# A change to a kernel

A Trainium2 kernel in Tile. Each change is traced through the code before it is run; then its result is given, and at the end why.

## The inputs

From the reference program:

~~~python
kernel_name = 'mk_macaron_d2_jaxref_r8_38b5b1'
~~~

The reference program's inputs, by name, type and shape:

~~~text
L0_attn_x: float32 [8, 256, 128]
L0_attn_w_q: float32 [128, 128]
L0_attn_w_k: float32 [128, 128]
L0_attn_w_v: float32 [128, 128]
L0_attn_w_o: float32 [128, 128]
L0_ffn_W_in: float32 [128, 128]
L0_ffn_in_norm_w: float32 [128]
L0_ffn_Wr: float32 [8, 128]
L0_ffn_expert_bias: float32 [8]
L0_ffn_Wg: float32 [8, 512, 128]
L0_ffn_Wu: float32 [8, 512, 128]
L0_ffn_Wd: float32 [8, 128, 512]
L0_ffn_enorm_w: float32 [8, 128]
L0_ffn_out_norm_w: float32 [128]
L0_ffn_W_out: float32 [128, 128]
L1_attn_W_uv: float32 [128, 256]
L1_attn_W_o: float32 [128, 128]
L1_attn_rpe_in_w: float32 [1, 32]
L1_attn_rpe_hid_w: float32 [3, 32, 32]
L1_attn_rpe_ln_g: float32 [3, 32]
L1_attn_rpe_ln_b: float32 [3, 32]
L1_attn_rpe_out_w: float32 [32, 128]
L1_attn_decay_gamma: float32 [128]
L1_ffn_W_r: float32 [128, 128]
L1_ffn_W_k: float32 [128, 128]
L1_ffn_W_v: float32 [128, 128]
L1_ffn_mu_r: float32 [128]
L1_ffn_mu_k: float32 [128]
~~~

## The kernel

This version passes the check below. Parts that the changes do not touch are left out, as marked.

~~~python
from contextlib import ExitStack
from functools import partial
import concourse.bass as bass
import concourse.tile as tile
from concourse import mybir
from concourse.bass import ts
from concourse.masks import make_identity
from concourse._compat import with_exitstack
F32 = mybir.dt.float32
AF = mybir.ActivationFunctionType
ALU = mybir.AluOpType
AX = mybir.AxisListType
PSUM = bass.MemoryType.PSUM
P = 128
B, S, D = 8, 256, 128
NCH = 4
TPC = 4
CT = TPC * P
H, HD = 16, 8
E, DFF = 8, 512
NFC = DFF // P
FEAT, LAYERS = 32, 3
RMS_EPS = 1.1920928955078125e-07
LN_EPS = 1e-05
GAMMA_LOW = 0.99
BIG = 1e30
I32 = mybir.dt.int32
NTOK = B * S
ROW = D + 1
# ... lines 30 to 37 stand in the diff
def macaron_kernel(ctx: ExitStack, tc: tile.TileContext, a: dict, out: bass.AP):
    nc = tc.nc
    const = ctx.enter_context(tc.tile_pool(name="const", bufs=1))
    resid = ctx.enter_context(tc.tile_pool(name="resid", bufs=1))
    norm = ctx.enter_context(tc.tile_pool(name="norm", bufs=2))
    small = ctx.enter_context(tc.tile_pool(name="small", bufs=4))
    xntp = ctx.enter_context(tc.tile_pool(name="xntp", bufs=4))
    psum = ctx.enter_context(tc.tile_pool(name="psum", bufs=1, space=PSUM))
    turn = {"bank": 0, "pair": 0}
    def bank(name, tag=None):
        if tag is None:
            tag = ("sa", "sb", "px", "py", "pz")[turn["bank"] % 5]
            turn["bank"] += 1
        if tag[0] == "p":
            return bank_pair(name, tag)[:, 0, :]
        return psum.tile([P, 512], F32, tag=tag, name=name)
# ... lines 54 to 57 left out
        return psum.tile([P, 2, 512], F32, tag=tag, name=name)
    ident = const.tile([P, P], F32, tag="ident", name="ident")
    make_identity(nc, ident)
    ln_eps = const.tile([P, 1], F32, tag="ln_eps", name="ln_eps")
    nc.gpsimd.memset(ln_eps, LN_EPS)
    mhalf = const.tile([P, 1], F32, tag="mhalf", name="mhalf")
    nc.gpsimd.memset(mhalf, -0.5)
    rms_eps = const.tile([P, 1], F32, tag="rms_eps", name="rms_eps")
    nc.gpsimd.memset(rms_eps, RMS_EPS)
    x_src = a["x"].rearrange("b (i p) c -> p (b i) c", p=P)
    out_dst = out.rearrange("b (i p) c -> p (b i) c", p=P)
    xs = [resid.tile([P, TPC, D], F32, tag=f"x{c}", name=f"x{c}") for c in range(NCH)]
    def load_x(c):
        nc.sync.dma_start(xs[c], x_src[:, ts(c, TPC), :])
    def pack(name, widths, rows=P):
        t = const.tile([rows, sum(widths)], F32, tag=name, name=name)
        nc.sync.dma_start(t, a[name])
        cuts, o = [], 0
        for w in widths:
            cuts.append(t[:, o : o + w])
# ... lines 78 to 101 stand in the diff
    )
    rpe_g = rpe_g.rearrange("p (l f) -> p l f", l=LAYERS)
    rpe_b = rpe_b.rearrange("p (l f) -> p l f", l=LAYERS)
    rpe_hid, rpe_out = pack("pack4", [LAYERS * FEAT, D], rows=FEAT)
    rpe_hid = rpe_hid.rearrange("p (l f) -> p l f", l=LAYERS)
    wq_t, wk_t, wv_t, wo_t, decay, dft, idft, rw_r, rw_k, rw_v, mu_r, mu_k, w_uv, w_go = pack(
        "pack5", [D, D, D, D, D, 2 * 512, 4 * S, D, D, D, 1, 1, 2 * D, D]
    )
    dft = dft.rearrange("p (i f) -> p i f", i=2)
    idft = idft.rearrange("p (q m) -> p q m", q=4)
    om_r = const.tile([P, 1], F32, tag="om_r", name="om_r")
    om_k = const.tile([P, 1], F32, tag="om_k", name="om_k")
    def fold_mu():
        for dst, src in ((om_r, mu_r), (om_k, mu_k)):
            nc.vector.tensor_scalar(dst, src, -1.0, 1.0, ALU.mult, ALU.add)
    def transpose_tiles(src, name):
        pt = bank(name)
        for t in range(TPC):
            nc.tensor.transpose(pt[:, ts(t, P)], src[:, t, :], ident)
        return pt
    def bc_last(ap, n):
        return ap.unsqueeze(len(ap.shape)).to_broadcast([*ap.shape, n])
    def layernorm_t(c, name):
        x = xs[c]
        mean = small.tile([P, TPC], F32, tag="mean", name=f"mean_{name}")
        nc.vector.tensor_reduce(mean, x, AX.X, ALU.add)
        nc.vector.tensor_scalar(mean, mean, 1.0 / D, None, ALU.mult)
        xn = norm.tile([P, TPC, D], F32, tag="xn", name=f"xn_{name}")
        nc.vector.tensor_sub(xn, x, bc_last(mean, D))
        rs = small.tile([P, TPC], F32, tag="lnrs", name=f"lnrs_{name}")
        inv_rms(xn, rs, f"ln_{name}", ln_eps)
        nc.vector.tensor_mul(xn, xn, bc_last(rs, D))
        pt = transpose_tiles(xn, f"pxn_{name}")
        xt = xntp.tile([P, CT], F32, tag="xnt", name=f"xnt_{name}")
        nc.scalar.copy(xt, pt)
        return xt
    def inv_rms(src, dst, name, eps=rms_eps):
        n = src.shape[1]
        sq = norm.tile([P, n, D], F32, tag="sq", name=f"sq_{name}")
        nc.scalar.activation(sq, src, AF.Square)
        nc.vector.tensor_reduce(dst, sq, AX.X, ALU.add)
        nc.scalar.activation(dst, dst, AF.Sqrt, bias=eps, scale=1.0 / D)
        nc.vector.reciprocal(dst, dst)
    def project(xt, w, name):
        pp = bank(name).rearrange("p (t d) -> p t d", t=TPC)
        for t in range(TPC):
            nc.tensor.matmul(pp[:, t, :], xt[:, ts(t, P)], w, start=True, stop=True)
        return pp
    def add_to_x(c, pp, factor):
        nc.vector.scalar_tensor_tensor(xs[c], pp, factor, xs[c], ALU.mult, ALU.add)
    tf = const.tile([P, 4, D], F32, tag="tf", name="tf")
    filt = const.tile([P, 2, D], F32, tag="filt", name="filt")
    rpe = ctx.enter_context(tc.tile_pool(name="rpe", bufs=2))
    def filter_pieces():
        st = {}
        def first():
            st["h"] = rpe.tile([P, 2, FEAT], F32, tag="h", name="rpe_h0")
            for i in range(2):
                nc.scalar.activation(st["h"][:, i, :], rpe_in, AF.Silu, scale=idx_col[:, i : i + 1])
        def normed(l):
            h = st["h"]
            bs = rpe.tile([P, 2, 6], F32, tag="st", name=f"rpe_st{l}")
# ... lines 164 to 172 left out
        def scaled(l):
# ... lines 174 to 179 left out
            row = [P, 2, FEAT]
# ... lines 181 to 183 left out
        def turned(name):
            src = st["hn"]
            pt = bank(f"prpe_{name}", "sa")[0:FEAT, 0:S]
            for i in range(2):
                nc.tensor.transpose(pt[:, ts(i, P)], src[:, i, :], ident)
            st["ht"] = rpe.tile([FEAT, S], F32, tag="ht", name=f"rpe_ht_{name}")
            nc.vector.tensor_copy(st["ht"], pt)
        def hidden(l):
            ph = bank(f"prh{l}", "sa")[:, 0 : 2 * FEAT].rearrange("p (i f) -> p i f", i=2)
            for i in range(2):
                nc.tensor.matmul(ph[:, i, :], st["ht"][:, ts(i, P)], rpe_hid[:, l, :], start=True, stop=True)
            st["h"] = rpe.tile([P, 2, FEAT], F32, tag="h", name=f"rpe_h{l + 1}")
            nc.scalar.activation(st["h"], ph, AF.Silu)
            st["hn"] = st["h"]
        def last():
            pp = bank("prt", "sa")[:, 0 : 2 * D].rearrange("p (i d) -> p i d", i=2)
            for i in range(2):
                nc.tensor.matmul(pp[:, i, :], st["ht"][:, ts(i, P)], rpe_out, start=True, stop=True)
            nc.vector.tensor_copy(filt, pp)
        pieces = [first]
        for l in range(LAYERS):
            pieces += [
                partial(normed, l),
                partial(scaled, l),
                partial(turned, f"n{l}"),
                partial(hidden, l),
            ]
        return pieces + [partial(turned, "out"), last]
    def decay_pieces():
        st = {}
        def base_():
            st["lg"] = rpe.tile([P, D], F32, tag="lg", name="lg")
            nc.scalar.activation(st["lg"], decay, AF.Tanh, scale=0.5)
            half = 0.5 * (1.0 - GAMMA_LOW)
            nc.vector.tensor_scalar(st["lg"], st["lg"], half, GAMMA_LOW + half, ALU.mult, ALU.add)
        def power():
            nc.scalar.activation(st["lg"], st["lg"], AF.Ln)
            dec = rpe.tile([P, 2, D], F32, tag="dec", name="dec")
            for i in range(2):
                nc.scalar.activation(dec[:, i, :], st["lg"], AF.Exp, scale=idx_col[:, i : i + 1])
            nc.vector.tensor_mul(filt, filt, dec)
        def transform():
            pf = bank("ptf", "sa").rearrange("p (q d) -> p q d", q=4)
            for q in range(4):
                for i in range(2):
                    nc.tensor.matmul(
                        pf[:, q, :], dft[:, i, ts(q, P)], filt[:, i, :], start=(i == 0), stop=(i == 1)
# ... lines 231 to 233 left out
    win_r = const.tile([P, D + E], F32, tag="win_r", name="win_r")
    wmean = const.tile([P, 1], F32, tag="wmean", name="wmean")
    nc.vector.tensor_reduce(wmean, win, AX.X, ALU.add)
    nc.vector.tensor_scalar(wmean, wmean, 1.0 / D, None, ALU.mult)
    nc.vector.tensor_scalar(win, win, wmean, None, ALU.subtract)
    wrn = const.tile([P, E], F32, tag="wrn", name="wrn")
    nc.vector.tensor_scalar(wrn, wr_t, inw, None, ALU.mult)
    pwr = bank("pwr", "sa")[:, 0 : D + E]
    nc.tensor.transpose(pwr[:, 0:D], win, ident)
    nc.tensor.matmul(pwr[:, D : D + E], win, wrn, start=True, stop=True)
    nc.scalar.copy(win_r, pwr)
    wout_o = const.tile([P, D], F32, tag="wout_o", name="wout_o")
    def fold_out():
        nc.vector.tensor_scalar(wout_o, wout_t, onw, 0.5, ALU.mult, ALU.mult)
    thr = tabc[:, 0 : E * E].rearrange("p (e j) -> p e j", e=E)
    upto = tabc[:, E * E : 2 * E * E].rearrange("p (e f) -> p e f", e=E)
    o = 2 * E * E
# ... lines 251 to 257 stand in the diff
    def dispatch(f, c, mp):
        n = f"f{f}_{c}"
        st = {}
        def turned():
            x = xs[c]
            pt = bank(f"pxt_{n}", "sa")
            for t in range(TPC):
                nc.tensor.transpose(pt[:, ts(t, P)], x[:, t, :], ident)
            st["xt"] = xntp.tile([P, CT], F32, tag="xnt", name=f"xnt_{n}")
            nc.scalar.copy(st["xt"], pt)
            st["u"] = mp.tile([P, TPC, D + E], F32, tag="u", name=f"u_{n}")
            st["ss"] = small.tile([P, TPC], F32, tag="ss", name=f"ss_{n}")
        def measured():
            x = xs[c]
            bs = small.tile([P, TPC, 6], F32, tag="ast", name=f"ast_{n}")
            mv = small.tile([P, TPC, 2], F32, tag="amv", name=f"amv_{n}")
# ... lines 274 to 277 left out
            st["z"] = small.tile([P, TPC], F32, tag="z", name=f"z_{n}")
            nc.vector.tensor_scalar(st["z"], mv[:, :, 1], RMS_EPS, RMS_EPS * LN_EPS, ALU.mult, ALU.add)
        def product(i):
            pp = bank(f"pin_{n}_{i}", "sa" if f else None)[:, 0 : 2 * (D + E)]
            pp = pp.rearrange("p (j d) -> p j d", j=2)
            for j in range(2):
                nc.tensor.matmul(
                    pp[:, j, :], st["xt"][:, ts(2 * i + j, P)], win_r, start=True, stop=True
                )
            u = st["u"][:, 2 * i : 2 * i + 2]
            nc.scalar.copy(u, pp)
            sq = norm.tile([P, 2, D], F32, tag="sq", name=f"sqin_{n}_{i}")
            for j in range(2):
                t = 2 * i + j
                nc.scalar.activation(
                    sq[:, j], u[:, j, 0:D], AF.Square, accum_out=st["ss"][:, t : t + 1]
                )
        def normed():
            ri = small.tile([P, TPC], F32, tag="ri", name=f"ri_{n}")
            nc.vector.scalar_tensor_tensor(ri, st["ss"], 1.0 / D, st["z"], ALU.mult, ALU.add)
# ... lines 298 to 311 stand in the diff
                st["lb"] = small.tile(sh, F32, tag="lb", name=f"lb_{n}")
                nc.vector.tensor_add(st["lb"], st["lg"], eb.unsqueeze(1).to_broadcast(sh))
                st["one"] = small.tile([P, TPC, 2, E], F32, tag="one", name=f"one_{n}")
            lb, one = st["lb"], st["one"]
            mx = small.tile([P, TPC], F32, tag=f"mx{k}", name=f"mx{k}_{n}")
            nc.vector.tensor_reduce(mx, lb, AX.X, ALU.max)
            eq = small.tile(sh, F32, tag=f"eq{k}", name=f"eq{k}_{n}")
            nc.vector.tensor_tensor(eq, lb, bc_last(mx, E), ALU.is_equal)
            nc.vector.tensor_mul(eq, eq, order.unsqueeze(1).to_broadcast(sh))
            nc.vector.tensor_reduce(mx, eq, AX.X, ALU.max)
            nc.vector.tensor_tensor(one[:, :, k, :], eq, bc_last(mx, E), ALU.is_equal)
            if k == 0:
                nc.vector.scalar_tensor_tensor(lb, one[:, :, 0, :], -BIG, lb, ALU.mult, ALU.add)
# ... lines 325 to 333 stand in the diff
                nc.tensor.matmul(
                    pr[:, t + 1 :, :],
                    ones,
                    mask[:, t : t + 1, :].to_broadcast([P, TPC - 1 - t, E]),
                    start=False,
# ... lines 339 to 381 stand in the diff
        cum = t_([P, E], "cum")
        nc.vector.tensor_reduce(cum, over, AX.X, ALU.add)
        sh = [P, NT, E]
        le = t_(sh, "le")
# ... lines 386 to 416 stand in the diff
        nc.vector.tensor_reduce(mx, lsel, AX.X, ALU.max)
        nc.vector.tensor_sub(g, lsel, bc_last(mx, 2))
        nc.scalar.activation(g, g, AF.Exp)
        nc.vector.tensor_reduce(mx, g, AX.X, ALU.add)
# ... lines 421 to 444 stand in the diff
            n = f"f{f}_{t}"
            pg = bank_pair(f"pg_{n}").rearrange("p i (k t) -> p (i k) t", k=2)
            for k in range(NFC):
                nc.tensor.matmul(pg[:, k, :], w[t][:, ts(k, P)], ht[t], start=True, stop=True)
            sg = mp.tile([P, NFC, TT], F32, tag="sg", name=f"sg_{n}", bufs=1)
            nc.scalar.activation(sg, pg, AF.Silu)
            return sg
        def up(t, sg):
            n = f"f{f}_{t}"
            pu = bank_pair(f"pu_{n}").rearrange("p i (k t) -> p (i k) t", k=2)
# ... lines 455 to 458 left out
            hg[t] = mp.tile([P, NFC, TT], F32, tag="hg", name=f"hg_{n}", bufs=2)
            nc.vector.tensor_mul(hg[t], pu, sg)
        def down(t):
            n = f"f{f}_{t}"
            py = bank(f"py_{n}", "sb")[:, 0 : 2 * D].rearrange("p (s d) -> p s d", s=2)
            for s in range(2):
                for k in range(NFC):
                    nc.tensor.matmul(
                        py[:, s, :],
                        hg[t][:, k, ts(s, P)],
                        w[t][:, 2 * DFF + k * D : 2 * DFF + k * D + D],
                        start=(k == 0),
                        stop=(k == NFC - 1),
                    )
            yrow = mp.tile([P, 2, ROW], F32, tag="yrow", name=f"yrow_{n}", bufs=2)
            sq = mp.tile([P, 2, D], F32, tag="ysq", name=f"ysq_{n}", bufs=2)
            for s in range(2):
                nc.scalar.activation(sq[:, s], py[:, s], AF.Square, accum_out=yrow[:, s, D : D + 1])
# ... lines 477 to 489 stand in the diff
                    oob_is_err=False,
                )
                tc.declare_no_dep(ins.ins, group=f"y2{f}", reason="rows of their own")
                tc.add_to_no_dep_group(f"y2{f}", ins.ins)
        for t in range(3):
            fetch_weights(t)
        for t in range(3):
            fetch_rows(t)
        turn_rows(0)
        for t in range(NT):
            sg = gate(t)
            if t + 1 < NT:
                turn_rows(t + 1)
            up(t, sg)
            if t < len(pieces):
                pieces[t]()
            if t > 0:
                down(t - 1)
            if t + 3 < NT:
                fetch_rows(t + 3)
                fetch_weights(t + 3)
        down(NT - 1)
    def combine(f, c, gates, y2, mp):
        n = f"f{f}_{c}"
        st = {}
        def fetch():
            st["y"] = mp.tile([P, 2, TPC, ROW], F32, tag="y", name=f"y_{n}", bufs=2)
            for k in range(2):
                r = k * NTOK + c * CT
                nc.sync.dma_start(st["y"][:, k], y2[r : r + CT, :].rearrange("(t p) c -> p t c", p=P))
        def sums():
            y = st["y"]
            st["cf"] = small.tile([P, 2, TPC], F32, tag="cf", name=f"cf_{n}")
            nc.vector.tensor_scalar(st["cf"], y[:, :, :, D], 1.0 / D, RMS_EPS, ALU.mult, ALU.add)
            half = mhalf.unsqueeze(2).to_broadcast([P, 2, TPC])
            nc.gpsimd.tensor_tensor(st["cf"], st["cf"], half, ALU.pow)
        def added():
            y, cf = st["y"], st["cf"]
            nc.vector.tensor_mul(cf, cf, gates[:, ts(c, TPC), :].rearrange("p t k -> p k t"))
            acc = norm.tile([P, TPC, D], F32, tag="acc", name=f"acc_{n}")
            for t in range(TPC):
                nc.vector.tensor_scalar(acc[:, t], y[:, 0, t, 0:D], cf[:, 0, t : t + 1], None, ALU.mult)
            for t in range(TPC):
                nc.vector.scalar_tensor_tensor(
                    acc[:, t], y[:, 1, t, 0:D], cf[:, 1, t : t + 1], acc[:, t], ALU.mult, ALU.add
                )
            st["acc"] = acc
        def turned():
            acc = st["acc"]
            pt = bank(f"pan_{n}", "sa")
            for t in range(TPC):
                nc.tensor.transpose(pt[:, ts(t, P)], acc[:, t, :], ident)
            st["at"] = norm.tile([P, CT], F32, tag="at", name=f"at_{n}")
            nc.scalar.copy(st["at"], pt)
            st["ss"] = small.tile([P, TPC], F32, tag="ss", name=f"oss_{n}")
            sq = norm.tile([P, TPC, D], F32, tag="sq", name=f"osq_{n}")
            for t in range(TPC):
                nc.scalar.activation(sq[:, t], acc[:, t], AF.Square, accum_out=st["ss"][:, t : t + 1])
        def produced():
            ri = small.tile([P, TPC], F32, tag="ri", name=f"ori_{n}")
            nc.vector.tensor_scalar(ri, st["ss"], 1.0 / D, RMS_EPS, ALU.mult, ALU.add)
            nc.gpsimd.tensor_tensor(ri, ri, mhalf.to_broadcast([P, TPC]), ALU.pow)
            pp = bank(f"pout_{n}", "sb" if f else "sa").rearrange("p (t d) -> p t d", t=TPC)
            for t in range(TPC):
                nc.tensor.matmul(pp[:, t, :], st["at"][:, ts(t, P)], wout_o, start=True, stop=True)
            st["ri"], st["pp"] = ri, pp
        def update():
            x = xs[c]
            for t in range(TPC):
                nc.vector.scalar_tensor_tensor(
                    x[:, t], st["pp"][:, t], st["ri"][:, t : t + 1], x[:, t], ALU.mult, ALU.add
                )
        return fetch, sums, added, turned, produced, update
    def stagger(chunks, lag):
        n = len(chunks[0])
        for s in range(lag * (len(chunks) - 1) + n):
            for c, stages in enumerate(chunks):
                if 0 <= s - lag * c < n:
# ... lines 568 to 575 stand in the diff
    vs = [const.tile([P, TPC, H, 32], F32, tag=f"v{i}", name=f"v{i}") for i in range(2)]
    ms = [const.tile([P, 2, H, 32], F32, tag=f"m{i}", name=f"m{i}") for i in range(2)]
    def constant_pieces():
        def lanes(t):
            tc.keep_in_program_order(nc.gpsimd.memset(t, 0.0))
            for gp in range(2):
                col = (HD + 1) * gp + HD
                ones_col = t[:, :, ts(gp, H // 2), col : col + 1]
                tc.keep_in_program_order(nc.gpsimd.memset(ones_col, 1.0))
        def clear(t):
            tc.keep_in_program_order(nc.gpsimd.memset(t, 0.0))
        def ones_row(t):
            row = onehot.unsqueeze(2).to_broadcast([P, 4, CT])
            tc.keep_in_program_order(nc.gpsimd.tensor_copy(t, row))
# ... lines 590 to 594 left out
    def attention(mixing, leaving):
        scale = HD**-0.5
        with tc.tile_pool(name="at2", bufs=2, reuse_waits="tile") as a2:
            lns, normed, flat, qkc, osbs, ccs, cts, ess, tops = ({} for _ in range(9))
            def norm_sums(c):
                x = xs[c]
                st = small.tile([P, TPC, 6], F32, tag="ast", name=f"ast_{c}")
                mv = small.tile([P, TPC, 2], F32, tag="amv", name=f"amv_{c}")
# ... lines 603 to 606 left out
                rs = small.tile([P, TPC], F32, tag="ars", name=f"ars_{c}")
                nc.vector.tensor_scalar(rs, mv[:, :, 1], LN_EPS, None, ALU.add)
                nc.gpsimd.tensor_tensor(rs, rs, mhalf.to_broadcast([P, TPC]), ALU.pow)
                lns[c] = mv, rs
            def norm_rows(c):
                mv, rs = lns[c]
                xn = norm.tile([P, TPC, D], F32, tag="xn", name=f"xn_a_{c}")
                for t in range(TPC):
                    nc.vector.tensor_scalar(
                        xn[:, t, :], xs[c][:, t, :], mv[:, t, 0:1], rs[:, t : t + 1], ALU.subtract, ALU.mult
                    )
                normed[c] = xn
            def turn_rows(c):
                pt = bank(f"pxn_a_{c}", "sa")
                for t in range(TPC):
                    nc.tensor.transpose(pt[:, ts(t, P)], normed[c][:, t, :], ident)
                xt = xntp.tile([P, CT], F32, tag="xnt", name=f"xnt_a_{c}")
                nc.scalar.copy(xt, pt)
                flat[c] = xt
            def to_heads(c, i):
                pp = bank(f"pqk_{c}_{i}", "sa")
                nc.tensor.matmul(pp, (wq_t, wk_t)[i], flat[c], start=True, stop=True)
                if i == 0:
                    qkc[c] = a2.tile([P, 2, CT], F32, tag="qkc", name=f"qkc_{c}")
                nc.scalar.copy(qkc[c][:, i], pp)
                if i == 1:
                    there = tc.dram_tile([P, 2, CT], F32, name=f"heads{c}")
# ... lines 634 to 637 left out
            def values(c):
                pv = bank(f"pv_{c}", "sa").rearrange("p (t d) -> p t d", t=TPC)
# ... lines 640 to 645 left out
            def turn_back(b):
                pt = bank(f"pot_{b}", "sa")
# ... lines 648 to 650 left out
                pt = pt.rearrange("p (n e) -> p n e", e=32)
                pt = pt[:, :, 0 : 2 * (HD + 1)].rearrange("p n (k d) -> p n k d", k=2)
# ... lines 653 to 656 left out
            def turn_heads(b):
                pc = bank(f"pcc_{b}", "sa")[:, 0:S]
                for i in range(2):
                    rows = ccs[b][:, ts(i, H // 2)].rearrange("p n k d -> p (n k d)")
# ... lines 661 to 705 left out
            def top(s, jp, sc):
# ... lines 707 to 709 left out
                nc.vector.tensor_reduce(m, sc, AX.X, ALU.max, negate=True)
            def turn_top(s):
                b, g, c, col = place(s)
                pt = bank_pair(f"pmt_{s}", "py")[:, 0, 0:S]
                for i in range(2):
                    nc.tensor.transpose(
                        pt[:, ts(i, P)],
                        ms[b % 2][:, i, ts(g, 4), :].rearrange("p h d -> p (h d)"),
                        ident,
                    )
                qa = a2.tile([P, S], F32, tag="qa", name=f"qa_{s}")
                nc.vector.tensor_add(qa, pt, qs[c][:, g, col : col + S])
                tops[s] = qa
            def power(s, jp, sc):
                es = a2.tile([P, 2, 2, S], F32, tag="es", name=f"es_{s}_{jp}", bufs=4)
                nc.scalar.activation(es, sc, AF.Exp, scale=scale)
                ess[s, jp] = es
            def average(s):
                b, g, c, _ = place(s)
                if g == 0:
                    average.po = bank(f"po_{b}", "sb").rearrange("p (g s) -> p g s", g=2)
# ... lines 731 to 742 left out
                    nc.scalar.copy(osbs[b], average.po)
            last = 4 * B
            first, second = ({s: [] for s in range(last + 8)} for _ in range(2))
            def at(s, one, two, *more):
                first[s] += [one] if one else []
                second[s] += [p for p in (two, *more) if p]
            for c in range(NCH):
                o = 8 * c
                b = 2 * c
                at(o + 6, partial(turn_back, b), partial(turn_heads, b))
# ... lines 753 to 759 stand in the diff
                    at(o + 15, None, half1)
# ... lines 761 to 777 stand in the diff
                    if c:
                        at(o - 2, None, None, sums)
                        at(o - 1, None, None, added)
                    else:
                        at(o, sums, added)
                    k = o if c else 1
                    at(k, turned, produced, update, partial(norm_sums, n))
                    at(k + 1, None, partial(norm_rows, n), partial(turn_rows, n))
                    at(o + 3, None, partial(to_heads, n, 0))
                    at(o + 4, partial(to_heads, n, 1), None)
                    at(o + 5, partial(values, n), None)
            decays = decay_pieces()
            at(2, None, None, decays[0])
            at(3, None, None, decays[1])
            at(5, None, None, decays[2])
# ... lines 793 to 829 left out
    def channel_mix(f, store=False):
        with tc.tile_pool(name=f"cm{f}", bufs=2) as cp:
            xts = [layernorm_t(c, f"c{f}_{c}") for c in range(NCH)]
            for c in range(NCH):
# ... lines 834 to 836 left out
                for name, mu, om in (("r", mu_r, om_r), ("k", mu_k, om_k)):
                    xm = cp.tile([P, 2, S], F32, tag=f"x{name}", name=f"x{name}_{n}")
                    nc.gpsimd.tensor_scalar(xm, xt, mu, None, ALU.mult)
                    nc.vector.scalar_tensor_tensor(
                        xm[:, :, 1:S], xt[:, :, 0 : S - 1], om, xm[:, :, 1:S], ALU.mult, ALU.add
                    )
                    mixed.append(xm.rearrange("p b s -> p (b s)"))
                pr = project(mixed[0], rw_r, f"pr_{n}")
# ... lines 845 to 856 left out
    def gated_conv():
        with tc.tile_pool(name="gc", bufs=2) as gp:
# ... lines 859 to 873 left out
            for hb in range(2):
                prod = gp.tile([P, 4, 4, D], F32, tag="prod", name=f"prod_{hb}")
                for k in range(2):
                    pf = bank_pair(f"pvf_{hb}_{k}")
                    for part in range(2):
                        for i in range(2):
                            nc.tensor.matmul(
                                pf[:, part, :],
                                dft[:, i, ts(2 * part + k, P)],
# ... lines 883 to 887 left out
                    sh = [P, 4, D]
                    tr = tf[:, k : k + 1, :].to_broadcast(sh)
                    ti = tf[:, 2 + k : 3 + k, :].to_broadcast(sh)
                    tmp = [gp.tile(sh, F32, tag=f"tmp{i}", name=f"tmp{i}_{hb}_{k}") for i in range(4)]
# ... lines 892 to 897 left out
                for cc in range(2):
                    c = 2 * hb + cc
                    po = bank(f"pgo_{c}")
                    for b in range(2):
                        for q in range(4):
                            nc.tensor.matmul(
                                po[:, ts(b, S)],
# ... lines 905 to 909 left out
                    uo = gp.tile([P, CT], F32, tag="uo", name=f"uo_{c}")
# ... lines 911 to 913 left out
    def both(*pieces):
        def run():
            for piece in pieces:
                piece()
        return run
    def combined(f, gates, y2, gp):
        chunks = [combine(f, c, gates, y2, gp) for c in range(NCH)]
# ... lines 921 to 923 left out
        return [(sums, both(rest[0], fetch), *rest[1:]) for fetch, (_, sums, *rest) in zip(ahead, chunks)]
    EN = mybir.EngineType
    y2s = [tc.dram_tile([2 * NTOK, ROW], F32, name=f"y2{f}") for f in range(2)]
    with tc.manual_schedule(engines={EN.PE, EN.DVE, EN.Activation, EN.SP}):
        with tc.tile_pool(name="rows0", bufs=2) as gp:
            stagger([dispatch(0, c, gp) for c in range(NCH)], 4)
            early, idle = filter_pieces(), [fold_out, fold_mu, *constant_pieces()]
            idle += [lambda: None] * (len(early) - len(idle))
            gates = run_experts(0, y2s[0], gp, [both(*two) for two in zip(early, idle)])
            mixed = combined(0, gates, y2s[0], gp)
            attention(mixed, [dispatch(1, c, gp) for c in range(NCH)])
            gates = run_experts(1, y2s[1], gp, [])
            stagger(combined(1, gates, y2s[1], gp), 2)
    channel_mix(0)
    gated_conv()
    channel_mix(1, store=True)
def _constants():
    import numpy as np
    t = np.arange(S)[:, None]
    angle = np.pi * ((2 * np.arange(S)[None, :] + 1) * t % 1024) / 512.0
    dft = np.concatenate([np.cos(angle), -np.sin(angle)], axis=1)
# ... lines 945 to 951 stand in the diff
            np.tile(TT * np.arange(E), E),
            (e[None, :] <= e[:, None]).reshape(-1),
            np.repeat(t, E),
            np.tile(e, NT),
            t,
        ]
    )
    onehot = np.zeros((P, 1))
# ... lines 960 to 969 stand in the diff
        "idx_col": np.concatenate([p, p + P], axis=1),
        "onehot": onehot,
    }
def kernel(**inputs):
    import numpy as np
    import concourse.bacc as bacc
    from concourse.bass_utils import run_bass_kernel_spmd
    i = {k: np.asarray(v) for k, v in inputs.items()}
    wd = i["L0_ffn_Wd"].reshape(E, D, NFC, P)
    c = _constants()
    def heads(w):
        return w.reshape(4, 4, HD, D).transpose(3, 1, 0, 2).reshape(D, D)
    def rows(v):
        return np.tile(v.reshape(1, -1), (P, 1))
    def side_by_side(*arrays):
        return np.concatenate([v.astype(np.float32) for v in arrays], axis=1)
    def col(v):
        return v.reshape(P, 1)
    laid = {
        "x": i["L0_attn_x"],
        "pack1": side_by_side(
            i["L0_ffn_W_in"],
            i["L0_ffn_Wr"].T,
            col(i["L0_ffn_in_norm_w"]),
            rows(i["L0_ffn_expert_bias"]),
            c["tri"],
            c["slot"],
# ... lines 997 to 1002 stand in the diff
            c["idx_col"],
            c["onehot"],
            rows(i["L1_attn_rpe_in_w"]),
            rows(i["L1_attn_rpe_ln_g"]),
            rows(i["L1_attn_rpe_ln_b"]),
            col(i["L0_ffn_out_norm_w"]),
            i["L0_ffn_W_out"].T,
        ),
        "pack4": side_by_side(
            i["L1_attn_rpe_hid_w"].transpose(1, 0, 2).reshape(FEAT, -1), i["L1_attn_rpe_out_w"]
        ),
        "pack5": side_by_side(
            heads(i["L0_attn_w_q"]),
            heads(i["L0_attn_w_k"]),
            i["L0_attn_w_v"].reshape(2, 2, 4, HD, D).transpose(4, 1, 0, 2, 3).reshape(D, D),
            i["L0_attn_w_o"].reshape(D, 2, 2, 4, HD).transpose(1, 3, 2, 4, 0).reshape(D, D),
            rows(i["L1_attn_decay_gamma"]),
            c["dft"],
            c["idft"],
            i["L1_ffn_W_r"].T,
            i["L1_ffn_W_k"].T,
            i["L1_ffn_W_v"].T,
# ... lines 1025 to 1029 left out
        "wall": np.concatenate(
            [
                i["L0_ffn_Wg"].transpose(0, 2, 1),
                i["L0_ffn_Wu"].transpose(0, 2, 1),
                wd.transpose(0, 3, 2, 1).reshape(E, P, DFF),
                np.broadcast_to(i["L0_ffn_enorm_w"][:, None, :], (E, P, D)),
            ],
            axis=2,
# ... lines 1038 to 1041 left out
    for name, v in laid.items():
        v = np.ascontiguousarray(v)
# ... lines 1044 to 1051 left out
~~~

## The check

Each version is built for the chip and then run in the instruction-level simulator with its race detector on. The run must end, and the outputs must be finite and agree with the reference within bounds. A version can fail by a data race, a semaphore race, a deadlock, NaN or inf, wrong values, a read of memory that it has not written, or a refusal by the build. The simulator fills memory that was never written with NaN and refuses most reads of bytes that still belong to an earlier tile. Tile gives a tile its slot at its first write; tiles of one tag take their slots in the order in which the code first writes them, while other ready work may be reordered; a deadlock over slots is found when the kernel is built.

## Change 1, to the kernel above

~~~diff
--- before.py
+++ after.py
@@ -30,8 +30,6 @@
 TT = 256
 NT = (2 * NTOK + E * (TT - 1)) // TT
 REGION = NTOK
-HS_ROWS = E * REGION + TT + 1
-FILL = 4
 FAR = 1 << 20
 WALL = 3 * DFF + D
 @with_exitstack
@@ -78,24 +76,16 @@
             o += w
         return cuts
     load_x(0)
-    win, wr_t, inw, eb, tri, slot, base, order, tokid = pack(
-        "pack1", [D, E, 1, E, P, 2, E, E, NCH * TPC * 2]
+    win, wr_t, inw, eb, tri, slot, base, order, tokid, iota = pack(
+        "pack1", [D, E, 1, E, P, 2, E, E, NCH * TPC * 2, P]
     )
-    tokid = tokid.rearrange("p (t k) -> p t k", k=2).bitcast(I32)
+    tokid = tokid.rearrange("p (t k) -> p t k", k=2)
     for c in range(1, NCH):
         load_x(c)
     ones = const.tile([P, P], F32, tag="ones", name="ones")
     nc.vector.memset(ones, 1.0)
-    zero = const.tile([P, FILL * ROW], F32, tag="zero", name="zero")
-    nc.vector.memset(zero, 0.0)
     warm = const.tile([P, 1], F32, tag="warm", name="warm")
     nc.scalar.activation(warm, rms_eps, AF.Sqrt)
-    hs = tc.dram_tile([HS_ROWS, ROW], F32, name="hs")
-    region = hs[1 : 1 + E * REGION, :].rearrange("(e r) w -> e r w", e=E)
-    region = region[:, 0 : 4 * TT, :].rearrange("e (p r) w -> e p (r w)", p=P // E)
-    for e in range(E):
-        some = zero[ts(e, P // E), :].unsqueeze(1).to_broadcast([P // E, 16, FILL * ROW])
-        nc.sync.dma_start(region[e].rearrange("p (i w) -> p i w", i=16), some)
     (tabc,) = pack("pack2", [2 * E * E + 2 * NT * E + NT])
     idx_col, onehot, rpe_in, rpe_g, rpe_b, onw, wout_t = pack(
         "pack3", [2, 1, FEAT, LAYERS * FEAT, LAYERS * FEAT, 1, D]
@@ -251,7 +241,8 @@
     tof = tabc[:, o : o + NT * E].rearrange("p (t e) -> p t e", t=NT)
     eof = tabc[:, o + NT * E : o + 2 * NT * E].rearrange("p (t e) -> p t e", t=NT)
     tid = tabc[:, o + 2 * NT * E :]
-    hrows = [const.tile([P, TPC, 2, ROW], F32, tag=f"hrow{c}", name=f"hrow{c}") for c in range(NCH)]
+    h = tc.dram_tile([NTOK, D], F32, name="h")
+    held = const.tile([P, P], F32, tag="held", name="held")
     lsel = const.tile([P, NCH * TPC, 2], F32, tag="lsel", name="lsel")
     macc = const.tile([P, NCH + 1, E], F32, tag="macc", name="macc")
     nc.vector.memset(macc[:, 0, :], 0.0)
@@ -298,14 +289,15 @@
             if f == 0:
                 nc.scalar.activation(ri, ri, AF.Sqrt)
                 nc.vector.reciprocal(ri, ri)
-                nc.vector.tensor_copy(hrows[c][:, :, :, D].bitcast(I32), tokid[:, ts(c, TPC)])
             else:
                 nc.gpsimd.tensor_tensor(ri, ri, mhalf.to_broadcast([P, TPC]), ALU.pow)
             st["lg"] = small.tile([P, TPC, E], F32, tag="lg", name=f"lg_{n}")
             nc.vector.tensor_mul(st["lg"], st["u"][:, :, D : D + E], bc_last(ri, E))
+            st["h"] = norm.tile([P, TPC, D], F32, tag="hrow", name=f"hrow_{n}")
             for t in range(TPC):
-                u = st["u"][:, t, 0:D].unsqueeze(1).to_broadcast([P, 2, D])
-                nc.scalar.activation(hrows[c][:, t, :, 0:D], u, AF.Copy, scale=ri[:, t : t + 1])
+                nc.scalar.activation(
+                    st["h"][:, t], st["u"][:, t, 0:D], AF.Copy, scale=ri[:, t : t + 1]
+                )
         def choice(k):
             sh = [P, TPC, E]
             if k == 0:
@@ -325,9 +317,8 @@
             else:
                 st["mask"] = small.tile(sh, F32, tag="mask", name=f"mask_{n}")
                 nc.vector.tensor_add(st["mask"], one[:, :, 0, :], one[:, :, 1, :])
-        def places():
-            sh, sh2 = [P, TPC, E], [P, TPC, 2, E]
-            one, mask = st["one"], st["mask"]
+        def ranks():
+            mask = st["mask"]
             pr = bank(f"prank_{n}", "sa" if f else "sb")[:, 0 : TPC * E].rearrange("p (t e) -> p t e", t=TPC)
             nc.tensor.matmul(pr, tri, mask, start=True, stop=False)
             for t in range(TPC - 1):
@@ -339,43 +330,64 @@
                     stop=False,
                 )
             nc.tensor.matmul(
-                pr, ones, macc[:, c : c + 1, :].to_broadcast(sh), start=False, stop=True
+                pr, ones, macc[:, c : c + 1, :].to_broadcast([P, TPC, E]), start=False, stop=True
             )
+            st["pr"] = pr
+            nc.sync.dma_start(h[ts(c, CT), :].rearrange("(t p) d -> p t d", p=P), st["h"])
             cnt = small.tile([P, E], F32, tag="cnt", name=f"cnt_{n}")
             nc.vector.tensor_reduce(cnt, mask.rearrange("p t e -> p e t"), AX.X, ALU.add)
             nc.vector.tensor_add(macc[:, c + 1, :], macc[:, c, :], cnt)
+        def places():
+            sh, sh2 = [P, TPC, E], [P, TPC, 2, E]
+            one = st["one"]
+            at = small.tile(sh, F32, tag="at_row", name=f"at_row_{n}")
+            nc.vector.tensor_add(at, st["pr"], base.unsqueeze(1).to_broadcast(sh))
             both = small.tile(sh2, F32, tag="both", name=f"both_{n}")
-            nc.vector.tensor_mul(both, st["lg"].unsqueeze(2).to_broadcast(sh2), one)
-            nc.vector.tensor_reduce(lsel[:, ts(c, TPC), :], both, AX.X, ALU.add)
-            at = small.tile(sh, F32, tag="at_row", name=f"at_row_{n}")
-            nc.vector.tensor_add(at, pr, base.unsqueeze(1).to_broadcast(sh))
             nc.vector.tensor_mul(both, at.unsqueeze(2).to_broadcast(sh2), one)
             pos = small.tile([P, TPC, 2], F32, tag="pos", name=f"pos_{n}")
             nc.vector.tensor_reduce(pos, both, AX.X, ALU.add)
-            st["posi"] = small.tile([P, TPC, 2], I32, tag="posi", name=f"posi_{n}")
-            nc.vector.tensor_copy(st["posi"], pos)
+            posi = small.tile([P, TPC, 2], I32, tag="posi", name=f"posi_{n}")
+            nc.vector.tensor_copy(posi, pos)
+            cut = small.tile([P, 2, TPC, 2], I32, tag="cut", name=f"cut_{n}")
+            nc.vector.tensor_scalar(cut[:, 0], posi, 7, None, ALU.logical_shift_right)
+            nc.vector.tensor_scalar(cut[:, 1], posi, P - 1, None, ALU.bitwise_and)
+            st["cut"] = small.tile([P, 2, TPC, 2], F32, tag="cutf", name=f"cutf_{n}")
+            nc.vector.tensor_copy(st["cut"], cut)
+            nc.vector.tensor_mul(both, st["lg"].unsqueeze(2).to_broadcast(sh2), one)
+            nc.vector.tensor_reduce(lsel[:, ts(c, TPC), :], both, AX.X, ALU.add)
         def rows():
-            for t in range(TPC):
-                for k in range(2):
-                    ins = nc.gpsimd.indirect_dma_start(
-                        out=hs,
-                        out_offset=bass.IndirectOffsetOnAxis(ap=st["posi"][:, t, k : k + 1], axis=0),
-                        in_=hrows[c][:, t, k, :],
-                        in_offset=None,
-                    )
-                    tc.declare_no_dep(ins.ins, group=f"hs{f}", reason="rows of their own")
-                    tc.add_to_no_dep_group(f"hs{f}", ins.ins)
+            blocks = norm.tile([P, 2 * TPC, P], F32, tag="blocks", name=f"blocks_{n}", bufs=1)
+            inside = norm.tile([P, 2 * TPC, P], F32, tag="inside", name=f"inside_{n}", bufs=1)
+            ph = bank(f"pheld_{n}", "sa" if f else "sb")[:, 0:P]
+            for i in range(2 * TPC):
+                t, k = divmod(i, 2)
+                nc.vector.tensor_scalar(
+                    blocks[:, i], iota, st["cut"][:, 0, t, k : k + 1], None, ALU.is_equal
+                )
+                nc.vector.tensor_scalar(
+                    inside[:, i],
+                    iota,
+                    st["cut"][:, 1, t, k : k + 1],
+                    tokid[:, c * TPC + t, k : k + 1],
+                    ALU.is_equal,
+                    ALU.mult,
+                )
+                nc.tensor.matmul(
+                    ph, blocks[:, i], inside[:, i], start=(i == 0), stop=(i == 2 * TPC - 1)
+                )
+            if c == 0:
+                nc.vector.tensor_copy(held, ph)
+            else:
+                nc.vector.tensor_add(held, ph, held)
         halves, choices = ([partial(p, i) for i in range(2)] for p in (product, choice))
-        return turned, *halves, measured, normed, *choices, places, rows
+        return turned, *halves, measured, normed, *choices, ranks, places, rows
     def table(f, mp):
         def t_(shape, name, dt=F32):
             return mp.tile(shape, dt, tag=f"tab_{name}", name=f"tab_{name}_{f}", bufs=1)
         pc = bank(f"pcnt_{f}", "sb")[:, 0:E]
         nc.tensor.matmul(pc, ones, macc[:, NCH, :], start=True, stop=True)
-        cnt = t_([P, E], "cnt")
-        nc.vector.tensor_copy(cnt, pc)
         over = t_([P, E, E], "over")
-        nc.vector.tensor_tensor(over, bc_last(cnt, E), thr, ALU.is_gt)
+        nc.vector.tensor_tensor(over, bc_last(pc, E), thr, ALU.is_gt)
         nt = t_([P, E], "nt")
         nc.vector.tensor_reduce(nt, over, AX.X, ALU.add)
         nc.vector.tensor_mul(over, nt.unsqueeze(1).to_broadcast([P, E, E]), upto)
@@ -386,31 +398,25 @@
         nc.vector.tensor_tensor(le, cum.unsqueeze(1).to_broadcast(sh), tof, ALU.is_le)
         et = t_([P, NT], "et")
         nc.vector.tensor_reduce(et, le, AX.X, ALU.add)
+        tab = t_([P, NT], "tab", I32)
+        nc.vector.tensor_scalar(tab, et, float(E - 1), None, ALU.min)
         nc.vector.tensor_mul(le, le, nt.unsqueeze(1).to_broadcast(sh))
         j = t_([P, NT], "j")
         nc.vector.tensor_reduce(j, le, AX.X, ALU.add)
         nc.vector.tensor_sub(j, tid, j)
-        nc.vector.tensor_scalar(le[:, :, 0], et, float(E), None, ALU.is_lt)
-        nc.vector.tensor_mul(j, j, le[:, :, 0])
-        nc.vector.tensor_scalar(j, j, float(TT), None, ALU.mult)
-        tab = t_([P, 2, NT], "tab", I32)
-        row = t_([P, NT], "row")
-        near = t_([P, NT], "near")
-        nc.vector.tensor_scalar(near, et, float(E - 1), None, ALU.min)
-        nc.vector.scalar_tensor_tensor(row, near, float(REGION), j, ALU.mult, ALU.add)
-        nc.vector.tensor_scalar(tab[:, 0, :], row, 1.0, None, ALU.add)
-        nc.vector.tensor_copy(tab[:, 1, :], near)
-        nc.vector.tensor_tensor(le, bc_last(et, E), eof, ALU.is_equal)
-        nc.vector.tensor_mul(le, le, cnt.unsqueeze(1).to_broadcast(sh))
-        left = t_([P, NT], "left")
-        nc.vector.tensor_reduce(left, le, AX.X, ALU.add)
-        nc.vector.tensor_sub(left, left, j)
-        free = t_([P, NT, 2], "free")
-        nc.vector.tensor_tensor(free, bc_last(left, 2), slot.unsqueeze(1).to_broadcast([P, NT, 2]), ALU.is_le)
-        far = t_([P, 2, NT, 2], "far", I32)
-        nc.vector.tensor_scalar(far[:, 0], free, -float(FAR - 1), float(FAR - 1), ALU.mult, ALU.add)
-        nc.vector.tensor_scalar(far[:, 1], free, float(FAR), None, ALU.mult)
-        return tab, far
+        nc.vector.scalar_tensor_tensor(j, et, float(REGION // TT), j, ALU.mult, ALU.add)
+        sel = t_([P, NT, 2], "sel")
+        for s in range(2):
+            nc.vector.tensor_scalar(sel[:, :, s], j, slot[:, s : s + 1], None, ALU.is_equal)
+        pi = bank(f"pidx_{f}", "sb")[:, 0 : 2 * NT]
+        nc.tensor.matmul(pi, held, sel.rearrange("p t s -> p (t s)"), start=True, stop=True)
+        idx = t_([P, 2 * NT], "idx", I32)
+        nc.vector.tensor_scalar(idx, pi, -1.0, None, ALU.add)
+        src = t_([P, 2 * NT], "src", I32)
+        nc.vector.tensor_scalar(src, idx, NTOK - 1, None, ALU.bitwise_and)
+        dst = t_([P, 2 * NT], "dst", I32)
+        nc.vector.tensor_scalar(dst, idx, FAR - 1, None, ALU.bitwise_and)
+        return tab, src, dst
     def weigh_up(f, mp):
         g = mp.tile([P, NCH * TPC, 2], F32, tag="gates", name=f"gates_{f}", bufs=1)
         mx = mp.tile([P, NCH * TPC], F32, tag="gmx", name=f"gmx_{f}", bufs=1)
@@ -421,24 +427,29 @@
         nc.vector.reciprocal(mx, mx)
         nc.vector.tensor_mul(g, g, bc_last(mx, 2))
         return g
-    def experts(f, tab, far, y2, mp, pieces):
+    def experts(f, tab, src, dst, y2, mp, pieces):
         SP = mybir.EngineType.SP
         hst, w, ht, hg = {}, {}, {}, {}
         def fetch_weights(t):
             n = f"f{f}_{t}"
-            e = nc.values_load(tab[0:1, 1, t : t + 1], engines=[SP], min_val=0, max_val=E - 1)
+            e = nc.values_load(tab[0:1, t : t + 1], engines=[SP], min_val=0, max_val=E - 1)
             w[t] = mp.tile([P, WALL], F32, tag="w", name=f"w_{n}", bufs=4)
             nc.sync.dma_start(w[t], a["wall"][bass.ds(e, 1), :, :].rearrange("o p f -> p (o f)"))
         def fetch_rows(t):
             n = f"f{f}_{t}"
-            row = nc.values_load(tab[0:1, 0, t : t + 1], engines=[SP], min_val=1, max_val=HS_ROWS - TT)
-            hst[t] = mp.tile([P, 2, ROW], F32, tag="hst", name=f"hst_{n}", bufs=4)
-            nc.sync.dma_start(hst[t], hs[bass.ds(row, TT), :].rearrange("(s p) c -> p s c", p=P))
+            hst[t] = mp.tile([P, 2, D], F32, tag="hst", name=f"hst_{n}", bufs=4)
+            for s in range(2):
+                nc.gpsimd.indirect_dma_start(
+                    out=hst[t][:, s, :],
+                    out_offset=None,
+                    in_=h,
+                    in_offset=bass.IndirectOffsetOnAxis(ap=src[:, 2 * t + s : 2 * t + s + 1], axis=0),
+                )
         def turn_rows(t):
             n = f"f{f}_{t}"
             pt = bank(f"pht_{n}", "sa")[:, 0:TT]
             for s in range(2):
-                nc.tensor.transpose(pt[:, ts(s, P)], hst[t][:, s, 0:D], ident)
+                nc.tensor.transpose(pt[:, ts(s, P)], hst[t][:, s, :], ident)
             ht[t] = mp.tile([P, TT], F32, tag="ht", name=f"ht_{n}", bufs=2)
             nc.vector.tensor_scalar(ht[t], pt, inw, None, ALU.mult)
         def gate(t):
@@ -477,13 +488,10 @@
             nc.vector.tensor_mul(
                 yrow[:, :, 0:D], py, w[t][:, 3 * DFF : WALL].unsqueeze(1).to_broadcast([P, 2, D])
             )
-            idx = mp.tile([P, 2], I32, tag="idx", name=f"idx_{n}", bufs=3)
-            nc.vector.tensor_tensor(idx, hst[t][:, :, D].bitcast(I32), far[:, 0, t, :], ALU.bitwise_and)
-            nc.vector.tensor_tensor(idx, idx, far[:, 1, t, :], ALU.bitwise_or)
             for s in range(2):
                 ins = nc.gpsimd.indirect_dma_start(
                     out=y2,
-                    out_offset=bass.IndirectOffsetOnAxis(ap=idx[:, s : s + 1], axis=0),
+                    out_offset=bass.IndirectOffsetOnAxis(ap=dst[:, 2 * t + s : 2 * t + s + 1], axis=0),
                     in_=yrow[:, s, :],
                     in_offset=None,
                     bounds_check=2 * NTOK - 1,
@@ -568,8 +576,8 @@
                     stages[s - lag * c]()
     def run_experts(f, y2, gp, pieces):
         with tc.tile_pool(name=f"moe{f}", bufs=2, reuse_waits="tile") as mp:
-            tab, far = table(f, gp)
-            experts(f, tab, far, y2, mp, pieces)
+            tab, src, dst = table(f, gp)
+            experts(f, tab, src, dst, y2, mp, pieces)
         return weigh_up(f, gp)
     qks = [const.tile([P, 2, 4, CT], F32, tag=f"qk{i}", name=f"qk{i}") for i in range(2)]
     qs, ks = [t[:, 0] for t in qks], [t[:, 1] for t in qks]
@@ -753,7 +761,7 @@
                 at(o + 7, partial(out_heads, b), None)
                 at(o + 10, partial(turn_back, b + 1), partial(turn_heads, b + 1))
                 at(o + 11, partial(out_heads, b + 1), None)
-                turned, half0, half1, measured, normed_, choice0, choice1, places, rows = leaving[c]
+                turned, half0, half1, measured, normed_, choice0, choice1, ranks, places, rows = leaving[c]
                 if c < NCH - 2:
                     at(o + 12, None, turned)
                     at(o + 13, None, half0, measured)
@@ -761,17 +769,18 @@
                     at(o + 16, None, None, normed_)
                     at(o + 18, None, None, choice0)
                     at(o + 19, None, None, choice1)
-                    at(o + 20, None, None, places)
-                    at(o + 21, None, None, rows)
+                    at(o + 20, None, None, ranks)
+                    at(o + 21, None, None, places)
+                    at(o + 22, None, None, rows)
                 elif c == NCH - 2:
                     at(o + 12, turned, half0, measured)
                     at(o + 13, half1, None, normed_)
                     at(o + 14, None, choice0)
-                    at(o + 15, None, choice1, places, rows)
+                    at(o + 15, None, choice1, ranks, places, rows)
                 else:
                     at(o + 12, turned, half0, measured)
                     at(o + 13, half1, normed_, choice0, choice1)
-                    at(o + 14, places, rows)
+                    at(o + 14, ranks, places, rows)
                 if c + 1 < NCH:
                     n = c + 1
                     sums, added, turned, produced, update = mixing[n]
@@ -945,7 +954,7 @@
     p = np.arange(P)[:, None]
     e = np.arange(E)
     tok = np.arange(NCH * TPC)[None, :, None] * P + p[:, :, None]
-    tokid = np.concatenate([tok, tok + NTOK], axis=2).astype(np.int32).reshape(P, -1)
+    tokid = np.concatenate([tok, tok + NTOK], axis=2).reshape(P, -1) + 1
     t = np.arange(NT)
     table = np.concatenate(
         [
@@ -960,10 +969,11 @@
     onehot[HD::32] = 1.0
     return {
         "tri": p < p.T,
-        "slot": np.concatenate([p, p + P], axis=1),
-        "base": np.tile(REGION * e + 1, (P, 1)),
+        "slot": np.concatenate([p, p - 1], axis=1) / 2,
+        "base": np.tile(REGION * e, (P, 1)),
         "order": np.tile(E - e, (P, 1)),
-        "tokid": tokid.view(np.float32),
+        "tokid": tokid,
+        "iota": np.tile(p.T, (P, 1)),
         "tabc": np.tile(table, (P, 1)),
         "dft": dft.reshape(2, P, 512).transpose(1, 0, 2).reshape(P, -1),
         "idft": (dft.T / S).reshape(4, P, S).transpose(1, 0, 2).reshape(P, -1),
@@ -997,6 +1007,7 @@
             c["base"],
             c["order"],
             c["tokid"],
+            c["iota"],
         ),
         "pack2": c["tabc"].astype(np.float32),
         "pack3": side_by_side(
~~~

### Trace

1. Hunks in order.
   - Constants: `HS_ROWS` and `FILL` go.
   - Loads: `pack1` gains `iota` (128 columns); `tokid` stays fp32. `zero`, `hs` and the fill DMAs go.
   - Persistent tiles: the `hrows` tiles go; DRAM tile `h` [2048,128] and SBUF `held` [128,128] arrive.
   - `normed`: writes `st["h"]` (norm, tag `hrow`).
   - `places` is split: `ranks` makes the PSUM tile `pr` and stores `h`; `places` reads `st["pr"]` one stage later.
   - `rows`: one-hot matmuls into `held` replace the scatter.
   - `table`: returns `tab, src, dst`, with a matmul of `held` and `sel` in an `sb` bank.
   - `experts`: rows are gathered from `h` through `src`; results are scattered through `dst`.
   - Attention schedule: `ranks`, `places`, `rows` at o+20, o+21, o+22 for c = 0, 1.
   - Host: `tokid` becomes token+1, `slot` p/2 and (p-1)/2, `base` 2048e, `iota` 0..127.

2. Index arithmetic. A position is 2048e + rank, below 16384. The shift by 7 gives a block 0..127, and the mask by 127 a place inside it. `nc.tensor.matmul(ph, blocks[:, i], inside[:, i], ...)` contracts over tokens, giving `held[block, inside]` = token+1. Eight matmuls form one group, with start at i = 0 and stop at i = 7. The c = 0 copy initialises `held`; later trips take one PSUM and one SBUF input on VectorE, which is legal. No byte of `held` is read before it is written.

3. Table. NT = 6136 // 256 = 23, so `sel` has 46 columns. Tile j of expert e gives 8e+j; p/2 equals it at p = 2(8e+j), and (p-1)/2 at the next block. Does an unused tile match anything? There et = 8 and j is at least 64, while `slot` reaches 63.5, so `pi` is 0 and idx is -1. Then `src` is 2047, a valid row, and `dst` is 1048575, past `bounds_check=2 * NTOK - 1`, hence skipped. For a real row, id & 2047 is the token. `tab` is clamped to 7. These agree.

4. Operands. `bc_last(pc, E)` is one PSUM operand beside SBUF `thr`, legal on VectorE. The bitwise operations read and write int32 in SBUF. GpSimd touches no PSUM: `indirect_dma_start` uses DRAM `h`, SBUF `src` and SBUF `hst`. The hand-declared exemption on `hs` is gone and `h` has none, so the store, the gathers and the next phase's store are tracked accesses. Space falls: four `hrow` tiles of 4128 bytes and `zero` leave; `blocks` and `inside` add 8 KiB, two `hrow` buffers 4 KiB.

5. Lifetime of `pr`, f = 0. The tag is `sb`, and the pool has `bufs=1`. `stagger` with lag 4 runs ranks of chunk 0 at s = 7, then chunk 1 stage 3 (`measured`, no bank). At s = 8 chunk 0 comes first with `places`, ahead of chunk 1's `normed` and chunk 2's `turned`. For chunk 1, s = 11 is followed only by chunk 2's `measured`; s = 12 opens with its `places`. Chunk 3 has nothing after it. No other `sb` tile intervenes.

6. Lifetime of `pr`, f = 1. The tag is now `sa`, one slot. For c = 0, o = 0: `at(o + 20, None, None, ranks)` puts ranks in `second[20]`, and places in `second[21]`. Which other `sa` tiles fall between? For c = 1, o = 8: `at(o + 12, None, turned)` is `second[20]`, appended after ranks because c ascends. Its code is `pt = bank(f"pxt_{n}", "sa")` followed by four transposes. For c = 2, o = 16: `at(o + 5, partial(values, n), None)` is `first[21]`, also `sa`. So the transposes of `turned` for chunk 1 need the slot that `pr` of chunk 0 holds until `nc.vector.tensor_add(at, st["pr"], ...)` in `places`.

7. Can VectorE reach that add while TensorE is stopped? The region is under `tc.manual_schedule(engines={EN.PE, EN.DVE, EN.Activation, EN.SP})`, so PE and DVE follow the written order. TensorE stands at the chunk 1 transposes, with everything of the following step behind them. Before `places`, VectorE must pass one step of the attention loop. That step includes `turn_top`, with `nc.tensor.transpose` into a `py` pair and then `nc.vector.tensor_add(qa, pt, ...)`, and `top`, a reduction of scores. The loop that calls them is left out, but they take a step index `s` and 21 lies inside `last = 32`. One full step lies between `second[20]` and `second[21]`, so such a pair is expected there.

8. The cycle: PE transposes of `turned` (chunk 1) wait for the `sa` slot; the slot waits for the VectorE add in `places` (chunk 0); that add stands behind VectorE work on `turn_top`; that work waits for PE transposes queued behind `turned`. ScalarE cannot break it, as it does not read `pr`. Before the change the matmuls into `pr` and its only read were in one piece, so no `sa` write could come between them.

9. The same at c = 1, o = 8: ranks is in `second[28]`, places in `second[29]`. Chunk 2 has `at(o + 12, turned, half0, measured)`, putting `half0` (an `sa` product) in `second[28]` after ranks, and `half1` in `first[29]`. The conflict repeats. At c = 2 and c = 3, ranks and places are neighbours in one `second` list, so those close.

10. Is `pp` in `combine`, handed from `produced` to `update`, a counterexample? No: `at(k, turned, produced, update, ...)` places both side by side in `second[k]`. `average.po` is held across steps, but on `sb`. Thus no printed `sa` tile of the attention phase is held over a step except `pr`.

11. Weighing: index values, operands and DRAM ordering hold up. The certain structural fault is a single-slot `sa` tile held over a step in which other `sa` tiles are written first on an in-order TensorE. The reservation is that the step loop is unprinted. The forecast is a deadlock over the slot, found when the kernel is built.

Verdict before the run: it deadlocks (chance of passing: 10 in 100).

### Result

The version deadlocked.

~~~text
DeadlockException: Deadlock detected!
Tile pxt_f1_1_3392 (needed by I-3393, InstMatmult from kernel.py::256) is waiting for a slot of tag 'sa' of pool 'psum' (bufs=1); all of that tag's slots are held by prank_f1_0_3382.
If the tiles on a line above must be live at the same time, raise bufs= for their tag or give some of them another tag.
  line 1059, in kernel: with tile.TileContext(nc) as tc:
~~~

## Trying a fix

Steps 6 to 8 found this fault. `prank_f1_0_3382` is chunk 0's `pr`, holding the one `sa` buffer; `pxt_f1_1_3392` is chunk 1's `turned`, whose transpose I-3393 waits. The repair must read `pr` inside `ranks`; this also mends step 9's repeat, without another PSUM buffer.

~~~diff
--- before.py
+++ after.py
@@ -333,5 +333,6 @@
                 pr, ones, macc[:, c : c + 1, :].to_broadcast([P, TPC, E]), start=False, stop=True
             )
-            st["pr"] = pr
+            st["at"] = small.tile([P, TPC, E], F32, tag="at_row", name=f"at_row_{n}")
+            nc.vector.tensor_add(st["at"], pr, base.unsqueeze(1).to_broadcast([P, TPC, E]))
             nc.sync.dma_start(h[ts(c, CT), :].rearrange("(t p) d -> p t d", p=P), st["h"])
             cnt = small.tile([P, E], F32, tag="cnt", name=f"cnt_{n}")
@@ -341,6 +342,5 @@
             sh, sh2 = [P, TPC, E], [P, TPC, 2, E]
             one = st["one"]
-            at = small.tile(sh, F32, tag="at_row", name=f"at_row_{n}")
-            nc.vector.tensor_add(at, st["pr"], base.unsqueeze(1).to_broadcast(sh))
+            at = st["at"]
             both = small.tile(sh2, F32, tag="both", name=f"both_{n}")
             nc.vector.tensor_mul(both, at.unsqueeze(2).to_broadcast(sh2), one)
~~~

The only reader of `pr` now follows its matmuls in the same piece, so the slot frees before chunk 1's `turned` is written. The SBUF tile `at_row` lives one stage longer, but `small` has four buffers and each chunk writes one, so no space is added. The deadlock stopped the build early: the immediate shift and mask on int32, the gathers through `src` and the `held` matmuls have not run and may hide a second fault. A pass is likelier than not. Chance of passing: 77 in 100.

The patched version passed the check.

The run confirms that the build and simulation complete and agree with the reference, though the patched version was not run on a chip. The patch cures the fault: in neither phase does any chunk's `pr` outlive `ranks` now, though by step 5 phase f = 0 had no conflict to cure. The try says that the repair must read `pr` inside `ranks`, which is too strong: putting `places` directly after `ranks` in the same list, as the code does for c = 2, would also keep other `sa` tiles out from between them. It gives up part of the change: VectorE now adds `base` in `ranks`, ahead of `cnt`, so that add no longer gets a stage of delay. No other printed place needs mending.

## Why change 1 failed

The rule is that tiles of one tag get their slots in written order, and a slot is freed only after the last access to its tile, which here is its last reader. With one slot, the next tile's first write therefore waits for that reader. If that write is written before the reader, there is a deadlock when the reader in turn stands behind work that waits for the write, as in-order engines can bring about. Writing it after the reader avoids this. The rule comes from the terms printed under "The check" and from the message.

The kernel before the change had the matmuls and the read in one `places`, so no `sa` write came between them.

On a chip. The build stops while the instructions are being ordered, so no program exists and nothing reaches a chip.

The trace in hindsight. Step 6 decided it, and it holds.

Step 9 is false in "At c = 2 and c = 3, ranks and places are neighbours in one `second` list". For c = 3 the call is `at(o + 14, ranks, places, rows)`, whose argument `one` goes to `first`. So `ranks` is in `first[38]` and `places` in `second[38]`. No other printed `at` call reaches step 38, and the patched version keeps this line.

Steps 1 and 2 give the stored value as token+1, which holds for k = 0 alone. The host line `np.concatenate([tok, tok + NTOK], axis=2).reshape(P, -1) + 1` makes it token+2049 for k = 1. This does not touch the verdict.

Steps 7 and 8 rested on the unprinted step loop for the VectorE work in between. The runs settle that a cycle existed and that reading `pr` inside `ranks` removes it, but not which VectorE instruction closed it.

To carry over. When a piece that fills a single-slot PSUM tile is split so that its last read moves to a later schedule step, list every piece between the two in the per-step lists and check whether any first writes a tile of the same tag. If one does, check whether the moved read can still be reached while that write waits; if it cannot, the build deadlocks.
